# A change to a kernel

A Trainium2 kernel in raw Bass. Each change is traced through the code before it is run; then its result is given, and at the end why.

## The inputs

From the reference program:

~~~python
kernel_name = 'mk_macaron_d1_jaxref_r8_ac37a9'
_drawn_inputs = setup_inputs
def setup_inputs(seed: int=0):
    np.random.seed(seed)
    _w = jnp.asarray
    def _L0_attn_setup():
        import jax, jax.numpy as jnp
        import numpy as np
        D_MODEL = 128
        NUM_HEADS = 16
        D_K = D_MODEL // NUM_HEADS
        BATCH, SEQ = (2, 256)
        key = jax.random.key(seed)
        k = jax.random.split(key, 5)
        std = np.sqrt(2.0 / (D_MODEL + D_MODEL)).astype(np.float32)
        return {'x': jax.random.normal(k[0], (BATCH, SEQ, D_MODEL), dtype=jnp.float32), 'WQ': jax.random.normal(k[1], (D_MODEL, D_MODEL), dtype=jnp.float32) * std, 'WK': jax.random.normal(k[2], (D_MODEL, D_MODEL), dtype=jnp.float32) * std, 'WV': jax.random.normal(k[3], (D_MODEL, D_MODEL), dtype=jnp.float32) * std, 'WO': jax.random.normal(k[4], (D_MODEL, D_MODEL), dtype=jnp.float32) * std}
    _L0_attn_in = _L0_attn_setup()
    def _L0_ffn_setup():
        import jax, jax.numpy as jnp
        import numpy as np
        B, T, D, H, E, TOPK = (2, 256, 128, 256, 8, 2)
        key = jax.random.key(seed)
        ks = jax.random.split(key, 5)
        s_in = 1.0 / np.sqrt(D)
        s_hid = 1.0 / np.sqrt(H)
        return {'x': jax.random.normal(ks[0], (B, T, D), dtype=jnp.float32), 'gate_w': jax.random.normal(ks[1], (E, D), dtype=jnp.float32) * s_in, 'w1': jax.random.normal(ks[2], (E, H, D), dtype=jnp.float32) * s_in, 'w2': jax.random.normal(ks[3], (E, D, H), dtype=jnp.float32) * s_hid, 'w3': jax.random.normal(ks[4], (E, H, D), dtype=jnp.float32) * s_in}
    _L0_ffn_in = _L0_ffn_setup()
    _d = {'L0_attn_x': _L0_attn_in['x'], 'L0_attn_WQ': _L0_attn_in['WQ'], 'L0_attn_WK': _L0_attn_in['WK'], 'L0_attn_WV': _L0_attn_in['WV'], 'L0_attn_WO': _L0_attn_in['WO'], 'L0_ffn_gate_w': _L0_ffn_in['gate_w'], 'L0_ffn_w1': _L0_ffn_in['w1'], 'L0_ffn_w2': _L0_ffn_in['w2'], 'L0_ffn_w3': _L0_ffn_in['w3']}
    _x0 = _d['L0_attn_x']
    _d['L0_attn_x'] = jax.random.normal(jax.random.fold_in(jax.random.key(seed), 1), (16, 256, 128), dtype=_x0.dtype)
    del _x0
    return _d
def setup_inputs(seed=0):
    import zlib
    import numpy as np
    out = dict(_drawn_inputs(seed))
    spreads = {}
    factors = {}
    for name, (base, spread) in spreads.items():
        noise = np.random.default_rng([zlib.crc32(name.encode()), seed]).standard_normal(out[name].shape)
        drawn = base * np.exp(spread * noise) if base else spread * noise
        out[name] = jnp.asarray(drawn.astype(out[name].dtype))
    for name, factor in factors.items():
        out[name] = (out[name] * factor).astype(out[name].dtype)
    return out
~~~

## The kernel

This version passes the check below. Parts that the changes do not touch are left out, as marked.

~~~python
from contextlib import ExitStack
import numpy as np
import concourse.bass as bass
from concourse import mybir
F32 = mybir.dt.float32
F16 = mybir.dt.float16
BF16 = mybir.dt.bfloat16
I32 = mybir.dt.int32
ALU = mybir.AluOpType
ACT = mybir.ActivationFunctionType
AX = mybir.AxisListType
P = 128
D = 128
SEQ = 256
HEADS, DK = 16, 8
# ... lines 16 to 21 left out
PAIRS = 8
HALF = 64
PARTS = 5
S_COLS = PARTS * HALF
# ... lines 26 to 59 left out
D_S = 1
# ... lines 61 to 65 left out
def done(n, depth=0):
    return n + 1 + depth
def build_macaron(nc, x_in, w_up1, w_up3, w_down, w_small, out, batches):
    groups = batches * SEQ // GTOK
    assert groups == GROUPS and batches == 2 * GROUPS
    rows = [n * SLOTS for n in NT]
    sorted_x = [nc.dram_tensor(f"sorted_x{k}", (rows[k], 2 * D), F16, kind="Internal").ap() for k in range(SETS)]
    qk_rows = [nc.dram_tensor(f"qk_rows{k}", (P, 4, GTOK), F16, kind="Internal").ap() for k in range(2)]
    sorted_y = [nc.dram_tensor(f"sorted_y{k}", (rows[k], D), F32, kind="Internal").ap() for k in range(SETS)]
    ctx = ExitStack()
    with ctx:
        def sb(name, shape, dt):
            return ctx.enter_context(nc.sbuf_tensor(name, shape, dt))
        def sem(name):
            return ctx.enter_context(nc.semaphore(name))
        X = sb("X", [P, groups * TILES * D], F32)
        w1h = sb("w1h", [P, E * HID], F16)
        w1l = sb("w1l", [P, E * HID], F16)
        w3h = sb("w3h", [P, E * HID], F16)
        w3l = sb("w3l", [P, E * HID], F16)
        w2h = sb("w2h", [P, CHUNKS * D], F16)
        w2l = sb("w2l", [P, CHUNKS * D], F16)
        NSMALL = 4 * D + E
        wsh = sb("wsh", [P, NSMALL], F16)
        wsl = sb("wsl", [P, NSMALL], F16)
        wsmall_f = sb("wsmall_f", [P, NSMALL], F32)
        ident = sb("ident", [P, P], F32)
        ident_h = sb("ident_h", [P, P], F16)
        ident_b = sb("ident_b", [P, P], BF16)
        causal = sb("causal", [P, 2, P], BF16)
        causal_t = sb("causal_t", [P, 2, P + HALF], BF16)
        rank = sb("rank", [P, ALL, E], F32)
        earlier = sb("earlier", [P, P], BF16)
        ones_b = sb("ones_b", [P, P], BF16)
        zeros = sb("zeros", [P, 2 * D], F16)
        ones_h = sb("ones_h", [P, 2 * D], F16)
        value_row = sb("value_row", [P, 2 * D // 32, 32], F32)
        bounds = sb("bounds", [P, E, ETILES], F32)
        before = sb("before", [P, E, E], F32)
        tile_no = sb("tile_no", [P, NTMAX, E - 1], F32)
        stats = sb("stats", [P, TILES, 6], F32)
        meanvar = sb("meanvar", [P, TILES, 2], F32)
        var_eps = sb("var_eps", [P, TILES], F32)
        minus_half = sb("minus_half", [P, TILES], F32)
        rstd = sb("rstd", [P, TILES], F32)
        xn = sb("xn", [P, TILES, D], F32)
        xh = sb("xh", [P, 2, GTOK], F16)
        xl = sb("xl", [P, 2, GTOK], F16)
        r_stats = sb("r_stats", [P, GROUPS, TILES, 6], F32)
        r_meanvar = sb("r_meanvar", [P, GROUPS, TILES, 2], F32)
        r_var_eps = sb("r_var_eps", [P, GROUPS, TILES], F32)
        r_rstd = sb("r_rstd", [P, GROUPS, TILES], F32)
        r_shift = sb("r_shift", [P, GROUPS, TILES], F32)
        r_xn = sb("r_xn", [P, 2, TILES, D], F32)
        warm = sb("warm", [P, 2], F32)
        xs = sb("xs", [P, ALL, 2 * D], F16)
        xth = sb("xth", [P, 2, 2, GTOK], F16)
        logit = sb("logit", [P, ALL, E], F32)
        masked = sb("masked", [P, ALL, E], F32)
        score = sb("score", [P, ALL, E], F32)
        hot1 = sb("hot1", [P, ALL, E], F32)
        hot2 = sb("hot2", [P, ALL, E], F32)
        comb = sb("comb", [P, max(DT), E], F32)
        top = sb("top", [P, 6, ALL], F32)
        chosen = sb("chosen", [P, RTMAX + 1, E], BF16)
        over = sb("over", [P, E, ETILES], F32)
        ntiles = sb("ntiles", [P, E], F32)
        shares = sb("shares", [P, E, E], F32)
        start = sb("start", [P, E], F32)
        passed = sb("passed", [P, NTMAX, E - 1], F32)
        expert = sb("expert", [P, NTMAX], F32)
        woffset = sb("woffset", [P, SETS, NTMAX + 1], I32)
        place = sb("place", [P, RTMAX, E], F32)
        rowf = sb("rowf", [P, 2, RTMAX], F32)
        row = sb("row", [P, SETS, 2, RTMAX], I32)
        weight = sb("weight", [P, 2, 2, ALL], F32)
        yg = sb("yg", [P, D_YG, 2, D], F32)
        qksplit = sb("qksplit", [P, 2, 4, GTOK], F16)
# ... lines 144 to 151 stand in the diff
        pt = pt_flat[:, :].rearrange("p (a b) -> p a b", a=D_PT)
        ot = sb("ot", [P, 2, HG, SEQ], F32)
        rden = sb("rden", [P, 2, HEADS], F32)
        on = sb("on", [P, 2, D], F32)
        oh = sb("oh", [P, SEQ], F16)
        ol = sb("ol", [P, SEQ], F16)
        wstage = zc[:, :, :, :, :].rearrange("p a b c d -> p (a b c d)").bitcast(F32)[:, 0:12 * 512]\
            .rearrange("p (k n) -> p k n", n=512)
        taken = [0]
        def part_of(n, shape, dt=F16):
            size = n * int(np.prod(shape)) // (1 if dt is F32 else 2)
            cols = pt_flat[:, taken[0]:taken[0] + size]
            taken[0] += size
            assert taken[0] <= D_PT * 3 * 512
            if dt is not F32:
                cols = cols.bitcast(dt)
            if len(shape) == 1:
                return cols.rearrange("p (n a) -> p n a", n=n)
            return cols.rearrange("p (n a b) -> p n a b", n=n, a=shape[0])
        silu = part_of(D_H, [2 * SLOTS], F32)
        prod = part_of(D_H, [2 * SLOTS], F32)
        hidh = part_of(D_HID, [2 * SLOTS])
        hidl = part_of(D_HID, [2 * SLOTS])
        xd = part_of(2, [2, SLOTS])
        yw = ot[:, :, :, :].rearrange("p a b c -> p (a b c)")[:, 0:D_YW * 2 * D].rearrange("p (n a) -> p n a", n=D_YW)
        xt_first = part_of(D_XT, [2, SLOTS])
        xt_second = qksplit[:, :, :, :].rearrange("p a b c -> p (a b c)")[:, 0:D_XT * 2 * SLOTS]\
            .rearrange("p (n a b) -> p n a b", n=D_XT, a=2)
        bank = ctx.enter_context(nc.psum_tensor("bank", [P, 8, 512], F32))
        B_H1, B_H3, B_T = 0, 2, 5
        B_Y = 4, 7
        B_S, B_ST, B_O = 0, 2, 5
        B_M0, B_M1 = 6, 7
        t_bank = bank[:, B_T, 0:SLOTS].bitcast(F16)
        def y_half(n):
            return bank[:, B_Y[(n - (U_SECOND if n >= U_SECOND else 0)) % 2], 0:2 * D]
        def rt_bank(g):
            return bank[:, B_H1 + g % 2, :].bitcast(F16)
        def rg_bank(g):
            return bank[:, B_H3 + g % 2, 0:TILES * E]
        x_loaded = [sem(f"x_loaded{g}") for g in range(GROUPS)]
        small_loaded = sem("small_loaded")
        w_loaded = [sem(f"w_loaded{k}") for k in range(12)]
        w_hi = sem("w_hi")
        w_lo = sem("w_lo")
        consts = sem("consts")
        ln_stats = sem("ln_stats")
        ln_mean = sem("ln_mean")
        eps_added = sem("eps_added")
        rstd_done = sem("rstd_done")
        xn_done = sem("xn_done")
        m0_ready = sem("m0_ready")
        m0_hi = sem("m0_hi")
        m0_freed = sem("m0_freed")
        rt_ready = sem("rt_ready")
        rt_copied = sem("rt_copied")
        rg_ready = sem("rg_ready")
        rg_copied = sem("rg_copied")
        comb_done = sem("comb_done")
        y_added = sem("y_added")
        y_weighted = sem("y_weighted")
        h1_ready = sem("h1_ready")
        h3_ready = sem("h3_ready")
        silu_done = sem("silu_done")
        prod_done = sem("prod_done")
        hi_done = sem("hi_done")
        lo_done = sem("lo_done")
        y_ready = sem("y_ready")
        y_copied = sem("y_copied")
        t_ready = sem("t_ready")
        t_copied = sem("t_copied")
        r_stated = sem("r_stated")
        r_mean = sem("r_mean")
        r_eps_added = sem("r_eps_added")
        r_rstd_done = sem("r_rstd_done")
        r_shift_made = sem("r_shift_made")
        r_scaled = sem("r_scaled")
        r_xn_first = sem("r_xn_first")
        r_xn_done = sem("r_xn_done")
        xs_hi = sem("xs_hi")
        xs_lo = sem("xs_lo")
        gate_step = sem("gate_step")
        gate_diff = sem("gate_diff")
        gate_tanh = sem("gate_tanh")
        hot_done = sem("hot_done")
        rows_done = sem("rows_done")
        tiles_done = sem("tiles_done")
        zeroed = [sem(f"zeroed{k}") for k in range(SETS)]
        scattered = [sem(f"scattered{k}") for k in range(SETS)]
        xt_loaded = [sem(f"xt_loaded{k}") for k in range(2 * D_XT)]
        y_stored = [sem(f"y_stored{k}") for k in range(D_IO)]
        gathered = [sem(f"gathered{k}") for k in range(D_YG)]
        x_sum = sem("x_sum")
# ... lines 245 to 250 stand in the diff
        exp_done = sem("exp_done")
        pv_done = sem("pv_done")
        o_copied = sem("o_copied")
        m1_ready = sem("m1_ready")
        m1_freed = sem("m1_freed")
        oh_done = sem("oh_done")
        ol_done = sem("ol_done")
        rden_done = sem("rden_done")
        on_done = sem("on_done")
        x_attn = sem("x_attn")
        qk_stored = sem("qk_stored")
        zc_done = [sem("zc_done0"), sem("zc_done1")]
        vaug_set = sem("vaug_set")
        zc_set = sem("zc_set")
        out_done = sem("out_done")
        held = sem("held")
        def hold(eng, what, value):
            eng.wait_ge(what, value)
            eng.sem_inc(held, 1)
        def no_use(eng, use, count):
            if count is m1_freed:
                eng.wait_ge(m1_freed, use)
                eng.wait_ge(m1_ready, use + 1)
            eng.sem_inc(count, 1)
        CONSTS = 22
        block = ctx.enter_context(nc.Block())
        M0_ATT = 2
        FIRST = 10
        ROUTED = FIRST
        assert batches == FIRST + 6
        def m0_route(g):
            return M0_ATT + (6 * g + 15 if g < 4 else (40, 43, 45, 48)[g - 4])
        M0_SUMS = 0, 1, M0_ATT + 37, M0_ATT + 47
        def m0_use(g, which=0):
            if g < 2 or g == 2 and which < 3:
                return M0_ATT + 4 * g + which
            if g == groups - 1:
                return M0_ATT + (36, 38, 39, 42)[which]
            return M0_ATT + 6 * g - 6 + which + (2 if which == 3 else 0)
        def y_place(s, i):
            k = Y_TILE[s] + i
            return k % D_IO, k // D_IO
        def stores(s, y):
            return (sum(NT[:s + 1]) + D_IO - 1 - y) // D_IO
        def x_place(s, i):
            k = Y_TILE[s] + i - (Y_SECOND if s >= SECOND else 0)
            ring, first = (xt_second, D_XT) if s >= SECOND else (xt_first, 0)
            return ring[:, k % D_XT], xt_loaded[first + k % D_XT], k // D_XT
        def tile_before(s, i):
            k = Y_TILE[s] + i - D_XT
            return None if k < (Y_SECOND if s >= SECOND else 0) else k + U_TILE[0]
        def block_end(k):
            p = 1 if k >= T_DENSE[1] else 0
            return U_DENSE[p] + E * (k - T_DENSE[p]) + E - 1
        EARLY = 2 * TILES
        ADD_STEPS = RT[1] // 2
        GATHERS = ([(0, t, k) for t in range(RT[0]) for k in range(2)],
                   [(s, t, k) for s in (2, 3) for t in range(RT[s]) for k in range(2)])
        def gather_unit(p, d):
            return U_TILE[3] + 2 + 9 * d // 13 if p else U_TILE[1] + 2 + 7 * d // 10
        assert gather_unit(0, 2 * EARLY - 1) + 2 * LAG < U_SECOND
        assert gather_unit(0, len(GATHERS[0]) - 1) < U_SECOND
        assert gather_unit(1, len(GATHERS[1]) - 1) + LAG < U_END
        def add_units(b):
            return [(1, 2 * b + v) for v in (0, 1)]
        def b_ok(b):
            return not isinstance(b, int) or b < batches
        def G_ok(g):
            return not isinstance(g, int) or g < groups
        AHEAD = 4
        def score_bank(b, q, u):
            k = AHEAD + u
            seq, pos = (b + 1, q + 1) if k < PAIRS else (b + 2, q + 2)
            return None if isinstance(seq, int) and seq >= batches else (seq, pos, k % PAIRS)
# ... lines 325 to 332 left out
        def _(sp):
            xv = x_in.rearrange("(t p) d -> p t d", p=P)
            Xv = X[:, :].rearrange("p (t d) -> p t d", d=D)
# ... lines 336 to 373 left out
            def keep_products(g, par):
                hold(sp, m0_freed, m0_use(g, 2) + 1)
                for half in range(2):
                    if not isinstance(g, int) or g > 1:
                        hold(sp, zc_done[half], 48 * (g - 1))
                sp.dma_start(qk_rows[par], qksplit[:, par]).then_inc(qk_stored, 16)
            def stack(g, par, half):
                hold(sp, qk_stored, 16 * (g + 1))
                if not isinstance(g, int) or g > 1:
                    hold(sp, st_ready, done(PAIRS * (2 * g - 3) + 4 * half + 3))
                src = qk_rows[par].rearrange("(h i) c t -> i c h t", i=2 * DK)
                pairs = slice(4 * half, 4 * half + 4)
                for r, parts in enumerate((slice(1, 3), slice(1, 4, 2), slice(0, 3, 2))):
                    for side in range(2):
                        part = (parts.start, (parts.start + (parts.step or 1)))[side]
                        sp.dma_start(zc[r:P:8, par, side, pairs, :], src[:, part, pairs, :])\
                            .then_inc(zc_done[half], 16)
            def place_max(b, q):
                hold(sp, m1_freed, (max_use(b - 1) + 1) if not isinstance(b, int) or b > 0 else 1)
                e = q % 2
                for a in range(2):
                    r = HALF * (a + 1) - 1
                    sp.dma_start(zc[r:r + 1, (q // 2) % 2, 0, :, e * SEQ:(e + 1) * SEQ],
                                 negmax_t[a:HEADS:2, q % 2, :]).then_inc(m_placed, 16)
# ... lines 398 to 459 left out
        def _(pool):
            ps = nc.gpsimd
            ps.memset(zeros[:, :], 0.0).then_inc(consts, 1)
            ps.memset(minus_half[:, :], -0.5).then_inc(consts, 1)
            ps.memset(ident[:, :], 0.0).then_inc(consts, 1)
            pool.wait_ge(consts, 3)
            ps.affine_select(out=ident[:, :], in_=ident[:, :], compare_op=ALU.not_equal, fill=1.0, base=0,
                             pattern=[[-1, P]], channel_multiplier=1).then_inc(consts, 1)
            pool.wait_ge(consts, 4)
            ps.tensor_copy(ident_h[:, :], ident[:, :]).then_inc(consts, 1)
            ps.tensor_copy(ident_b[:, :], ident[:, :]).then_inc(consts, 1)
            def routing_constants():
                ps.iota(rank[:, :, :], pattern=[[0, ALL], [-1, E]], base=E, channel_multiplier=0,
                        allow_small_or_imprecise_dtypes=True).then_inc(consts, 1)
                ps.memset(ones_b[:, :], 1.0).then_inc(consts, 1)
                ps.memset(earlier[:, :], 1.0).then_inc(consts, 1)
                ps.memset(chosen[:, RTMAX, :], 0.0).then_inc(consts, 1)
                ps.memset(before[:, :, :], 1.0).then_inc(consts, 1)
                ps.iota(bounds[:, :, :], pattern=[[0, E], [SLOTS, ETILES]], base=0, channel_multiplier=0,
                        allow_small_or_imprecise_dtypes=True).then_inc(consts, 1)
                ps.iota(tile_no[:, :, :], pattern=[[1, NTMAX], [0, E - 1]], base=0, channel_multiplier=0,
                        allow_small_or_imprecise_dtypes=True).then_inc(consts, 1)
                pool.wait_ge(consts, 13)
                ps.affine_select(out=earlier[:, :], in_=earlier[:, :], compare_op=ALU.is_ge, fill=0.0,
                                 base=-1, pattern=[[1, P]], channel_multiplier=-1).then_inc(consts, 1)
                ps.affine_select(out=before[:, :, :], in_=before[:, :, :], compare_op=ALU.is_ge, fill=0.0,
                                 base=-1, pattern=[[1, E], [-1, E]], channel_multiplier=0).then_inc(consts, 1)
                ps.memset(ones_h[:, :], 1.0).then_inc(consts, 1)
                ps.memset(value_row[:, :, :], 0.0).then_inc(consts, 1)
                pool.wait_ge(consts, 17)
                ps.memset(value_row[:, :, DK:DK + 1], 1.0).then_inc(consts, 1)
            def masks():
                ps.memset(causal[:, :, :], 0.0).then_inc(consts, 1)
                ps.memset(causal_t[:, :, :], 0.0).then_inc(consts, 1)
                pool.wait_ge(consts, 20)
                ps.affine_select(out=causal[:, :, :], in_=causal[:, :, :], compare_op=ALU.is_ge, fill=NEG,
                                 base=0, pattern=[[0, 2], [-1, P]], channel_multiplier=1).then_inc(consts, 1)
                ps.affine_select(out=causal_t[:, :, :], in_=causal_t[:, :, :], compare_op=ALU.is_ge, fill=NEG,
                                 base=-HALF, pattern=[[0, 2], [1, P + HALF]], channel_multiplier=-1)\
                    .then_inc(consts, 1)
            def layer_norm(n):
                hold(pool, ln_mean, TILES * (n + 1))
                ps.tensor_scalar(var_eps[:, :], meanvar[:, :, 1], EPS, None, ALU.add).then_inc(eps_added, 1)
                pool.wait_ge(eps_added, done(n))
                ps.tensor_tensor(rstd[:, :], var_eps[:, :], minus_half[:, :], ALU.pow).then_inc(rstd_done, 1)
            def route_norm(s, g, buf):
                n = GROUPS * s + g
                hold(pool, r_mean, TILES * (n + 1))
                ps.tensor_scalar(r_var_eps[:, buf, :], r_meanvar[:, buf, :, 1], EPS, None, ALU.add)\
                    .then_inc(r_eps_added, 1)
                if s == 0:
                    ps.tensor_scalar(r_shift[:, buf, :], r_meanvar[:, buf, :, 0], -1.0, None, ALU.mult)\
                        .then_inc(r_shift_made, 1)
                pool.wait_ge(r_eps_added, done(n))
                ps.tensor_tensor(r_rstd[:, buf, :], r_var_eps[:, buf, :], minus_half[:, :], ALU.pow)\
                    .then_inc(r_rstd_done, 1)
                if s == 0:
                    pool.wait_ge(r_rstd_done, done(n))
                    pool.wait_ge(r_shift_made, n + 1)
                    ps.tensor_tensor(r_shift[:, buf, :], r_shift[:, buf, :], r_rstd[:, buf, :], ALU.mult)\
                        .then_inc(r_scaled, 1)
            FREE = 12
            def batch_pace(b, u):
                pool.wait_ge(st_ready, done(PAIRS * b + u))
            def first_pace(n):
                if n >= FREE:
                    pool.wait_ge(hi_done, done((n - FREE) * 7 // 10, D_H))
                elif n >= 4 and n % 2 == 0:
                    pool.wait_ge(rg_ready, min(GROUPS, 3 + n // 2))
            def scatter(s, t, pace=None, ks=range(2)):
                if t == 0 and 0 in ks:
                    pool.wait_ge(rows_done, s + 1)
                    pool.wait_ge(xs_lo, GROUPS * (s // SECOND) + -(-(R0[s] + RT[s]) // TILES))
                    pool.wait_ge(zeroed[s], 16)
                for k in ks:
                    if pace is not None:
                        pace(2 * t + k)
                    ps.indirect_dma_start(
                        out=sorted_x[s],
                        out_offset=bass.IndirectOffsetOnAxis(ap=row[:, s, k, t:t + 1], axis=0),
                        in_=xs[:, R0[s] + t, :], in_offset=None).then_inc(scattered[s], 16)
            def gather(s, t, ks=range(2)):
                if t == 0 and 0 in ks:
                    for y in range(D_IO):
                        pool.wait_ge(y_stored[y], 16 + 16 * stores(s, y))
                a = A_TILE[s] + t
                if a >= D_YG:
                    pool.wait_ge(x_sum, 2 * (a - D_YG + 1))
                for k in ks:
                    ps.indirect_dma_start(
                        out=yg[:, a % D_YG, k, :], out_offset=None, in_=sorted_y[s],
                        in_offset=bass.IndirectOffsetOnAxis(ap=row[:, s, k, t:t + 1], axis=0))\
                        .then_inc(gathered[a % D_YG], 16)
            routing_constants()
            for g in range(GROUPS):
                route_norm(0, g, g)
            for t in range(RT[0]):
                scatter(0, t, first_pace)
            for t in range(RT[1]):
                scatter(1, t, lambda n: first_pace(2 * RT[0] + n))
            masks()
            for d, (s, t, k) in enumerate(GATHERS[0]):
                pool.wait_ge(y_ready, done(gather_unit(0, d), D_HID))
                gather(s, t, [k])
# ... lines 564 to 571 stand in the diff
                for slot in range(PAIRS):
                    if slot == 3 and scores:
                        clamp(b + 1, q + 1)
                    if slot == 2 and q % 2 == 0 and ln:
                        layer_norm(G + 2)
                    if gathers and slot in (0, 1, 4, 5):
                        batch_pace(b, slot)
                        gather(*gathers[slot // 4], [slot % 2])
                    if slot == 1 and route is not None:
                        route_norm(1, *route)
                    for n, u in enumerate(moments):
                        if u == slot:
                            batch_pace(b, u)
                            scatter(2, (first + n) // 2, ks=[(first + n) % 2])
            clamp(0, 0)
            sent = 0
            for b in range(batches):
                moments = () if b <= ROUTED else (3, 4, 5, 6, 7) if b == ROUTED + 1 \
                    else (0, 1, 2, 4, 5, 6, 7) if b + 1 < batches else (0, 1, 2, 3, 4, 5)
                step(b, b % 4, b // 2, scores=b + 1 < batches, ln=b // 2 + 2 < groups,
                     gathers=add_units(b) if b < ADD_STEPS else (),
                     route=(b // 2 - 1, b // 2 % 2) if b % 2 and b > 1 else None, scatters=(sent, moments))
                sent += len(moments)
            route_norm(1, GROUPS - 1, GROUPS % 2)
            assert sent == 2 * RT[2]
            for d in range(2 * RT[3]):
                pool.wait_ge(hi_done, done(U_TILE[2] + LAG + 6 * d // 10, D_H))
                scatter(3, d // 2, ks=[d % 2])
            for d, (s, t, k) in enumerate(GATHERS[1]):
                pool.wait_ge(y_ready, done(gather_unit(1, d), D_HID))
                gather(s, t, [k])
        @block.scalar
        def _(act):
            s_ = nc.scalar
            act.sem_inc(silu_done, D_H)
            act.sem_inc(hi_done, D_H)
            act.sem_inc(y_copied, D_Y)
            for q in range(D_IO):
                act.sem_inc(y_stored[q], 16)
            act.sem_inc(exp_done, D_ST)
            act.sem_inc(o_copied, D_O)
            act.wait_ge(small_loaded, 16)
            s_.activation(wsh[:, :], wsmall_f[:, :], ACT.Copy, scale=WSCALE).then_inc(w_hi, 1)
            def x_high(use, par):
                act.wait_ge(m0_ready, done(use))
                s_.activation(xh[:, par, :], bank[:, B_M0, :], ACT.Copy).then_inc(m0_hi, 1)
            def normalise_first(g):
                act.wait_ge(r_scaled, g + 1)
                if g >= 2:
                    act.wait_ge(xs_lo, g - 1)
                for t in range(TILES):
                    s_.activation(r_xn[:, g % 2, t, :], X[:, (TILES * g + t) * D:(TILES * g + t + 1) * D], ACT.Identity,
                                  bias=r_shift[:, g, t:t + 1], scale=r_rstd[:, g, t:t + 1])\
                        .then_inc(r_xn_first, 1)
            def rows_high(s, g):
                if s == 0:
                    act.wait_ge(r_xn_first, TILES * (g + 1))
                else:
                    act.wait_ge(r_xn_done, TILES * (g + 1))
                s_.activation(xs[:, bass.ds(TILES * g, TILES), 0:D], r_xn[:, g % 2], ACT.Copy)\
                    .then_inc(xs_hi, 1)
            def transposed_first(g):
                act.wait_ge(rt_ready, g + 1)
                if g >= 2:
                    act.wait_ge(rg_ready, g - 1)
                s_.activation(xth[:, g % 2].rearrange("p a b -> p (a b)"), rt_bank(g), ACT.Copy)\
                    .then_inc(rt_copied, 1)
            def transposed(g):
                act.wait_ge(m0_ready, done(m0_route(g)))
                s_.activation(xth[:, 0].rearrange("p a b -> p (a b)"), bank[:, B_M0, :].bitcast(F16),
                              ACT.Copy).then_inc(m0_freed, 1)
            def tanh(n, t0, count):
                act.wait_ge(gate_diff, n + 1)
# ... lines 645 to 739 left out
            def max_copy(b, q, use):
# ... lines 741 to 743 left out
                s_.activation(negmax_t[0:HEADS, q % 2, :], bank[0:HEADS, B_M1, 0:SEQ], ACT.Copy).then_inc(m1_freed, 1)
# ... lines 745 to 747 left out
            def step(b, q, G, prev=True, route=None):
                for u in range(PAIRS):
# ... lines 750 to 752 left out
                    act.wait_ge(st_ready, done(PAIRS * b + u))
# ... lines 754 to 823 left out
        def _(dve):
# ... lines 825 to 828 left out
            dve.sem_inc(s_reduced, D_S)
# ... lines 830 to 832 left out
            def x_tile(t, n=1):
                return X[:, bass.ds(t * D, n * D)]
            def ln_stat(n, t, tile):
                v_.bn_stats(stats[:, t, :], x_tile(tile)).then_inc(ln_stats, 1)
            def ln_mean_of(n, t):
                hold(dve, ln_stats, TILES * n + t + 1)
# ... lines 839 to 853 left out
            def row_means(s, g, buf):
                for t in range(TILES):
                    hold(dve, r_stated, TILES * (GROUPS * s + g) + t + 1)
# ... lines 857 to 888 left out
            def first(src, peak, which, hot, t0, n):
                ts = slice(t0, t0 + n)
                link(v_.tensor_reduce(top[:, peak, ts], src[:, ts, :], AX.X, ALU.max))
                link(v_.tensor_tensor(score[:, ts, :], src[:, ts, :], bc(top[:, peak, ts], n), ALU.is_equal))
                link(v_.tensor_tensor(score[:, ts, :], score[:, ts, :], rank[:, ts, :], ALU.mult))
                link(v_.tensor_reduce(top[:, which, ts], score[:, ts, :], AX.X, ALU.max))
# ... lines 895 to 897 left out
            def second(t0, n, s=None):
                ts = slice(t0, t0 + n)
# ... lines 900 to 902 left out
                if s is not None:
                    routed = slice(R0[s], R0[s] + RT[s])
# ... lines 905 to 908 left out
            def places(s):
# ... lines 910 to 914 left out
                link(v_.tensor_reduce(ntiles[:, :], over[:, :, :], AX.X, ALU.add))
                link(v_.tensor_tensor(shares[:, :, :], ntiles[:, :].unsqueeze(1).broadcast_to([P, E, E]),
                                      before[:, :, :], ALU.mult))
                link(v_.tensor_reduce(start[:, :], shares[:, :, :], AX.X, ALU.add))
# ... lines 919 to 922 left out
            def rows_of_tokens(s):
                n = RT[s]
                dve.wait_ge(m0_freed, M0_SUMS[s] + 1)
                for k, hot in enumerate((hot1, hot2)):
                    link(v_.tensor_tensor(score[:, 0:n, :], hot[:, R0[s]:R0[s] + n, :], place[:, 0:n, :], ALU.mult))
                    link(v_.tensor_reduce(rowf[:, k, 0:n], score[:, 0:n, :], AX.X, ALU.add))
                v_.tensor_scalar(row[:, s, :, 0:n], rowf[:, :, 0:n], 1.0, None, ALU.mult).then_inc(rows_done, 1)
            def tile_experts(s):
# ... lines 931 to 934 left out
                link(v_.tensor_reduce(expert[:, 0:n], passed[:, 0:n, :], AX.X, ALU.add))
                v_.tensor_scalar(woffset[:, s, 0:n], expert[:, 0:n], float(HID), None, ALU.mult)\
                    .then_inc(tiles_done, 1)
            def weights(use, p, t0, n):
                ts = slice(t0, t0 + n)
# ... lines 940 to 944 left out
            def combine(p):
                n = DT[p]
                ts, cs = slice(D0[p], D0[p] + n), slice(0, n)
# ... lines 948 to 989 left out
                        n = U_DENSE[p] + E * m + e
                        if n + LAG < U_END:
                            product(n + LAG)
                        if n + LAG - 1 < U_END:
                            low_part(n + LAG - 1)
                        weighted_add(p, m, e)
                        beside(n)
            def weight_low(k):
                cols = slice(k * 512, (k + 1) * 512)
                for n, (hi, lo) in enumerate(((w1h, w1l), (w3h, w3l), (w2h, w2l))):
                    dve.wait_ge(w_hi, 2 + 3 * k + n)
                    v_.scalar_tensor_tensor(lo[:, cols], wstage[:, 3 * k + n, :], WSCALE, hi[:, cols],
                                            ALU.mult, ALU.subtract).then_inc(w_lo, 1)
            def statistics_first(g):
                dve.wait_ge(x_loaded[g], 16)
                statistics(0, g, g)
            for g in range(4):
                statistics_first(g)
            for g in range(GROUPS):
                if g >= 2:
                    logits_first(g - 2)
                if g == 5:
                    dve.wait_ge(rg_copied, 4)
                    dve.wait_ge(consts, 15)
                    highest(0, R0[1])
                    second(0, R0[1], 0)
                rows_low(0, g)
                if g < 2:
                    statistics_first(4 + g)
                if g == 2:
                    statistics_first(6)
                    statistics_first(7)
                if g == 5:
                    places(0)
                    rows_of_tokens(0)
                    weight_low(0)
                if g == 6:
                    weights(0, 0, 0, R0[1])
                    combine(0)
            weight_low(1)
            tile_experts(0)
            logits_first(GROUPS - 2)
            logits_first(GROUPS - 1)
            product(0)
            product(1)
            low_part(0)
            weight_low(2)
            product(2)
            low_part(1)
            def second_set(n):
                if n == 1:
                    weight_low(3)
                if n == 3:
                    dve.wait_ge(rg_copied, GROUPS)
                    highest(R0[1], RT[1])
                if n == 4:
                    second(R0[1], RT[1], 1)
                if n == 6:
                    places(1)
                if n == 7:
                    rows_of_tokens(1)
                if n == 9:
                    tile_experts(1)
                if n == 10:
                    weights(1, 0, R0[1], RT[1])
            dense(0, second_set)
            def q_low(G, par):
                dve.wait_ge(m0_hi, done(3 * G + 1))
                v_.scalar_tensor_tensor(qksplit[:, par, 0, :], bank[:, B_M0, :], 1.0 / WSCALE,
                                        qksplit[:, par, 1, :], ALU.mult, ALU.subtract).then_inc(m0_freed, 1)
            def k_low(G, par):
                dve.wait_ge(m0_hi, done(3 * G + 2))
                v_.scalar_tensor_tensor(qksplit[:, par, 3, :], bank[:, B_M0, :], 1.0 / WSCALE,
# ... lines 1063 to 1080 stand in the diff
                dve.wait_ge(m1_ready, done(use))
                v_.reciprocal(rden[:, qb, :], view[:, :, DK]).then_inc(rden_done, 1)
                dve.wait_ge(rden_done, 2 * (b - 1) + qb + 1)
                v_.tensor_tensor(on[:, qb, :].rearrange("p (h d) -> p h d", d=DK), view[:, :, 0:DK],
                                 rden[:, qb, :].unsqueeze(2).broadcast_to([P, HEADS, DK]), ALU.mult)\
                    .then_inc(m1_freed, 1)
            def o_low(b):
                dve.wait_ge(oh_done, b)
                v_.tensor_tensor(ol[:, :], bank[:, B_M1, 0:SEQ], oh[:, :], ALU.subtract).then_inc(m1_freed, 1)
            def x_add(b, u0, tail=False):
                dve.wait_ge(m1_ready, done(u0 + (3 if tail else 4)))
                v_.scalar_tensor_tensor(x_tile(2 * (b - 1), 2), bank[:, B_M1, 0:2 * D], 1.0 / WSCALE,
                                        x_tile(2 * (b - 1), 2), ALU.mult, ALU.add).then_inc(m1_freed, 1)
            def step(b, q, G, prev=True, adds=(), route=None, buf=None):
                odd = q % 2 == 1
                for k in range(PAIRS):
                    ahead = score_bank(b, q, k)
                    if ahead is not None:
                        row_max(*ahead)
                    if k == 3 and b_ok(b + 1):
                        combine_max(b + 1, q + 1)
                    if prev and k == 1:
                        o_norm(b, m1_use(b), 0)
                    if prev and k == 3:
                        o_norm(b, m1_use(b), 1)
                    if prev and k == 6:
                        o_low(b)
                    if odd and G_ok(G + 2):
                        if k == 2:
                            q_low(G + 2, (q // 2) % 2)
                        if k == 4:
                            k_low(G + 2, (q // 2) % 2)
                    if k in (5, 7) and adds:
                        add(*adds[k // 7])
                    if route is not None:
                        if k == 0:
                            dve.wait_ge(m1_freed, m1_use(b - 1) + 5)
                            row_stats(route, buf, range(TILES))
                            row_means(1, route, buf)
                        if k == 2:
                            normalise_rows(route, buf, range(2))
                        if k == 3:
                            normalise_rows(route, buf, range(2, TILES))
                        if k == 5:
                            rows_low(1, route)
                        if k == 7:
                            logits(route)
                    if b == ROUTED:
                        if k == 2:
                            dve.wait_ge(m0_freed, m0_route(3) + 2)
                            highest(R0[2], RT[2])
                        if k == 5:
                            second(R0[2], RT[2], 2)
                    if b == ROUTED + 1:
                        if k == 0:
                            places(2)
                        if k == 1:
                            rows_of_tokens(2)
                        if k == 6:
                            tile_experts(2)
                        if k == 7:
                            weights(2, 1, R0[2], RT[2])
                    if q % 2 == 0 and G_ok(G + 2):
                        n = G + 2
                        tile = TILES * (G + 2)
                        if k == 0:
                            for t in range(TILES):
                                ln_stat(n, t, tile + t)
                        if k == 1:
                            for t in range(TILES):
                                ln_mean_of(n, t)
                        if k == 4:
# ... lines 1153 to 1196 left out
            for k in range(PAIRS):
# ... lines 1198 to 1247 left out
        def _(pe):
# ... lines 1249 to 1270 left out
            def gates(into, buf):
                gate = slice(4 * D, 4 * D + E)
# ... lines 1273 to 1338 left out
            def dense_up(p, m, e, between=None):
# ... lines 1340 to 1343 left out
                for ready, read, b0, wh, wl in ((h1_ready, silu_done, B_H1, w1h, w1l),
                                                (h3_ready, prod_done, B_H3, w3h, w3l)):
                    pe.wait_ge(read, freed(n))
                    for c in range(2):
                        cols = slice(e * HID + c * P, e * HID + (c + 1) * P)
# ... lines 1349 to 1367 left out
            def down(n, offset):
                q = n % D_HID
                toks = [[slice(c * SLOTS + u * P, c * SLOTS + (u + 1) * P) for c in range(2)] for u in range(2)]
# ... lines 1371 to 1446 left out
            WQ, WK, WV, WO = (slice(k * D, (k + 1) * D) for k in range(4))
            def project(G, par, which):
# ... lines 1449 to 1453 left out
                else:
                    for t in range(TILES):
                        toks = slice(t * P, (t + 1) * P)
# ... lines 1457 to 1459 left out
            def side(a):
                return slice(HALF * a, HALF * (a + 1))
            def score_quarter(g, n):
                return ((0, 0), (3, HALF))[n] if g == 0 else ((1, 0), (2, 2 * HALF))[n]
            def score_products(b, q, u, G_z=None, b0=B_S, spare=0):
# ... lines 1465 to 1467 left out
                if not spare or PAIRS * b + u > spare:
                    pe.wait_ge(s_reduced, freed(PAIRS * b + u) - spare)
                for n in range(2):
                    for a in range(2):
                        rows = slice(HALF * a, HALF * (a + 1) - 1)
                        for g in range(2):
                            quarter, c0 = score_quarter(g, n)
                            keys = HALF * (quarter + 1)
                            q0 = e * SEQ + HALF * quarter
                            t_.matmul(bank[side(g), b0 + a, c0:c0 + keys], zc[rows, par, 0, u, q0:q0 + HALF],
# ... lines 1478 to 1483 left out
            def score_masks(b0=B_S):
                for a in range(2):
                    own = causal[side(a), :, HALF * a:HALF * (a + 1)]
                    for g in range(2):
                        parts = bank[side(g), b0 + a, 0:S_COLS].rearrange("p (s k) -> p s k", k=HALF)
                        last = t_.matmul(parts[:, g:PARTS:4 - g, :], one(a), own,
                                         start=False, stop=True, skip_group_check=True)
                last.then_inc(s_ready, 1)
            def score_t_products(b, q, u):
# ... lines 1493 to 1495 left out
                pe.wait_ge(exp_done, freed(PAIRS * b + u))
                for kb in range(2):
                    k0 = e * SEQ + kb * P
                    for a in range(2):
                        for g in range(2):
                            t_.matmul(bank[side(g), B_ST + a, kb * SEQ:SEQ + kb * P],
                                      zc[side(a), par, 1, u, k0 + HALF * g:k0 + HALF * (g + 1)],
                                      zc[side(a), par, 0, u, k0:(e + 1) * SEQ],
                                      start=kb == 0, stop=False, skip_group_check=True)
            def score_t_masks():
                for a in range(2):
                    t_.matmul(causal_ends(bank[side(0), B_ST + a, 0:384])[:, :, 0:HALF], one(a),
                              causal_t[side(a), :, HALF * (a + 1):HALF * a + P], start=False, stop=True, skip_group_check=True)
                    last = t_.matmul(causal_ends(bank[side(1), B_ST + a, 0:384]), one(a), causal_t[side(a), :, HALF * a:HALF * a + P],
                                     start=False, stop=True, skip_group_check=True)
                last.then_inc(st_ready, 1)
            def max_transpose(b, q, use):
# ... lines 1513 to 1515 left out
                dst = bank[0:HEADS, B_M1, 0:SEQ]
                t_.matmul(dst[:, 0:P], negmax_h[:, q % 2, 0, :], ident_h[:, :], start=True, stop=True)
                t_.matmul(dst[:, P:P + HALF], negmax_h[:, q % 2, 1, :], ident_h[:, HALF:P], start=True, stop=True)
                t_.matmul(dst[:, P + HALF:SEQ], negmax_h[:, q % 2, 1, :], ident_h[:, 0:HALF], start=True, stop=True)\
# ... lines 1520 to 1550 left out
            def o_project(use):
                pe.wait_ge(m1_freed, use)
                for qb in range(2):
                    toks = slice(qb * P, (qb + 1) * P)
                    last = split_product(bank[:, B_M1, toks], oh[:, toks], ol[:, toks], wsh[:, WO], wsl[:, WO])
                last.then_inc(m1_ready, 1)
            def step(b, q, G, prev=True, route=None):
                par = (q // 2 + 1) % 2
                for u in range(PAIRS):
# ... lines 1560 to 1615 left out
            for k in range(PAIRS):
# ... lines 1617 to 1630 left out
            pe.wait_ge(exp_done, done(PAIRS * batches - 1, D_ST))
# ... lines 1632 to 1668 left out
~~~

## The check

Each version is built for the chip and then run in the instruction-level simulator with its race detector on. The run must end, and the outputs must be finite and agree with the reference within bounds. A version can fail by a data race, a semaphore race, a deadlock, NaN or inf, wrong values, a read of memory that it has not written, or a refusal by the build. The simulator fills memory that was never written with NaN and refuses most reads of bytes that still belong to an earlier tile.

## Change 1, to the kernel above

~~~diff
--- before.py
+++ after.py
@@ -144,8 +144,7 @@
         zc = sb("zc", [P, 2, 2, PAIRS, GTOK], F16)
         yb = sb("yb", [P, D_IO, 2, D], F32)
         vaug = sb("vaug", [P, 2, TILES, HEADS, 32], F32)
-        negmax = sb("negmax", [P, 2, PAIRS, 2, PARTS], F32)
-        peak = sb("peak", [P, 2, 2, HEADS], F32)
+        negmax = sb("negmax", [P, 2, PAIRS, 2, PARTS + 1], F32)
         negmax_h = sb("negmax_h", [P, 2, 2, HEADS], F16)
         negmax_t = sb("negmax_t", [P, 2, SEQ], F16)
         pt_flat = sb("pt", [P, D_PT * 3 * 512], F32)
@@ -245,6 +244,7 @@
         s_ready = sem("s_ready")
         s_reduced = sem("s_reduced")
         m_combined = sem("m_combined")
+        m_joined = sem("m_joined")
         clamp_done = sem("clamp_done")
         m_placed = sem("m_placed")
         st_ready = sem("st_ready")
@@ -564,8 +564,15 @@
                 if d in (14, 20):
                     layer_norm(d // 20)
             def clamp(b, q):
-                hold(pool, m_combined, 4 * (b + 1))
-                ps.tensor_scalar(negmax_h[:, q % 2], peak[:, q % 2],
+                part = negmax[:, q % 2].rearrange("p h a s -> p s (h a)")
+                lower, upper = slice(0, HALF), slice(HALF, P)
+                hold(pool, s_reduced, done(PAIRS * b + PAIRS - 1, D_S))
+                ps.tensor_tensor(part[upper, 0, :], part[upper, 0, :], part[upper, 1, :], ALU.min).then_inc(m_joined, 1)
+                hold(pool, m_combined, done(b))
+                ps.tensor_tensor(part[lower, PARTS, :], part[lower, PARTS, :], part[lower, 1, :], ALU.min)\
+                    .then_inc(m_joined, 1)
+                pool.wait_ge(m_joined, 2 * (b + 1))
+                ps.tensor_scalar(negmax_h[:, q % 2], part[:, 0:PARTS + 1:PARTS, :],
                                  -MLIMIT, MLIMIT, ALU.max, ALU.min).then_inc(clamp_done, 1)
             def step(b, q, G, scores=True, ln=True, gathers=(), route=None, scatters=(None, ())):
                 first, moments = scatters
@@ -1063,18 +1070,13 @@
                                         qksplit[:, par, 2, :], ALU.mult, ALU.subtract).then_inc(m0_freed, 1)
             def row_max(b, q, k, b0=B_S):
                 dve.wait_ge(s_ready, done(PAIRS * b + k))
-                v_.tensor_reduce(negmax[:, q % 2, k],
+                v_.tensor_reduce(negmax[:, q % 2, k, :, 0:PARTS],
                                  bank[:, b0:b0 + 2, 0:S_COLS].rearrange("p a (s k) -> p a s k", k=HALF),
                                  AX.X, ALU.max, negate=True).then_inc(s_reduced, 1)
             def combine_max(b, q):
                 dve.wait_ge(s_reduced, done(PAIRS * b + PAIRS - 1, D_S))
-                lower, upper = slice(0, HALF), slice(HALF, P)
                 part = negmax[:, q % 2].rearrange("p h a s -> p (h a) s")
-                v_.tensor_copy(peak[lower, q % 2, 0, :], part[lower, :, 0]).then_inc(m_combined, 1)
-                v_.tensor_reduce(peak[lower, q % 2, 1, :], part[lower, :, 1:5], AX.X, ALU.min).then_inc(m_combined, 1)
-                v_.tensor_tensor(peak[upper, q % 2, 0, :], part[upper, :, 0], part[upper, :, 1], ALU.min)\
-                    .then_inc(m_combined, 1)
-                v_.tensor_reduce(peak[upper, q % 2, 1, :], part[upper, :, 2:5], AX.X, ALU.min).then_inc(m_combined, 1)
+                v_.tensor_reduce(part[:, :, PARTS], part[:, :, 2:PARTS], AX.X, ALU.min).then_inc(m_combined, 1)
             def o_norm(b, u0, qb):
                 use = u0 + qb
                 view = bank[:, B_M1, :].rearrange("p (h r) -> p h r", r=32)
~~~

### Trace

1. Hunks in order.
 - Buffers: `negmax` becomes [P, 2, PAIRS, 2, 6]; `peak` is removed.
 - A semaphore `m_joined` is added.
 - Pool `clamp`: waits for `s_reduced`, takes a min on the upper 64 partitions in slot 0, waits for `m_combined` at `done(b)`, takes a min on the lower 64 in slot 5, waits for `m_joined`, then clamps slots 0 and 5 into `negmax_h`.
 - DVE `row_max`: the output is sliced to `0:PARTS`.
 - DVE `combine_max`: four instructions become one reduce of slots 2..4 into slot 5, with one `m_combined` increment.

2. Space and names. `negmax` grows from 2\*8\*2\*5\*4 = 640 to 768 bytes per partition, and `peak` gave up 2\*2\*16\*4 = 256, so the net is 128 bytes less. The printed users of `peak` were `combine_max` and `clamp`, both rewritten; the `peak` in `first(src, peak, which, ...)` is a parameter. Whether left-out lines name the buffer cannot be seen. One more semaphore is small against the 256 on the core, of which some are reserved, though the exact total cannot be formed here.

3. Does the new split compute the same minima?
 - Old lower half: result 0 was slot 0; result 1 was the min of slots 1..4.
 - Old upper half: result 0 was min(0, 1); result 1 was the min of 2..4.
 - New: the DVE puts min(2, 3, 4) in slot 5 on all 128 partitions.
 - Lower: slot 5 becomes min(slot 5, slot 1) = min(1..4), and slot 0 is untouched.
 - Upper: slot 0 becomes min(0, 1), and slot 5 stays min(2..4).
 All four agree. Slice `0:PARTS + 1:PARTS` is 0:6:5, which picks 0 and 5 in that order, matching index 0 and 1 of `negmax_h[:, q % 2]`.

4. Layout. `"p h a s -> p s (h a)"` has element steps s = 1, a = 6, h = 12, so (h a) merges into 16 entries of step 6. Head order is 2h + a, the same as the old `"p (h a) s"`. The clamp input is [128, 2, 16] and the output [128, 2, 16]. The `row_max` output `negmax[:, q % 2, k, :, 0:PARTS]` is [128, 2, 5], and its reduced input [128, 2, 5, 64] covers S_COLS = 320. The reduce takes [128, 16, 3] into [128, 16]. Shapes hold.

5. Operand rules. Pool's operands are all `negmax` and `negmax_h`, which are SBUF; nothing on Pool touches PSUM. In each join both inputs and the output start on the same partition (64, or 0). Dim 0 carries the partitions, and later dims step within 768 bytes. The DVE reduce has one SBUF input, so no pair of inputs in different quadrants arises. Float32 elements sit at multiples of 4.

6. Is every slot written before it is read? Slots 0..4 of pair k come from `row_max(b, q, k)`. Slot 5 has exactly one first writer, the reduce in `combine_max`, over all partitions and 16 heads. Pool reads slot 5 only after `hold(pool, m_combined, done(b))`. For b = 0 that is 1, for b = 7 it is 8, for b = 15 it is 16, each matching one increment per batch. `combine_max` is called for b + 1 under `b_ok(b + 1)`; the call for batch 0 lies in left-out prologue lines, but its old four increments were needed by `clamp(0, 0)`, so it exists.

7. The first join: `hold(pool, s_reduced, done(PAIRS * b + PAIRS - 1, D_S))`. With `done(n, depth) = n + 1 + depth`, b = 0 gives 9, b = 7 gives 65, b = 15 gives 129. The DVE starts with `dve.sem_inc(s_reduced, D_S)`, that is 1, and each `row_max` adds 1, so 9 means all eight pairs of batch 0. The DVE queue is strict FIFO, and `row_max` takes pairs in order: prologue, then `score_bank` with k = 4..11. A count of 9 cannot be met by a later pair. No other printed increment touches `s_reduced`.

8. Can the first join collide with the DVE reduce, both running after `s_reduced`? Pool reads slots 0 and 1 and writes slot 0 on the upper half. The DVE reads 2, 3, 4 and writes 5. For each head the element sets {0, 1} and {2..5} are disjoint, so although the ranges interleave at a 24-byte pitch, no byte is shared. The second join does touch slot 5, but after `m_combined`.

9. Pool against itself. The clamp reads upper slot 0 and lower slot 5, the outputs of both joins. `pool.wait_ge(m_joined, 2 * (b + 1))` gives 2 at b = 0, 16 at b = 7 and 32 at b = 15, and both joins increment once per clamp. The GPSIMD page says consecutive Pool instructions need such a completion wait where cores cross; here it stands anyway. Upper slot 5 is covered by `m_combined`, and lower slot 0 by `s_reduced`.

10. Reuse is the new hazard: Pool now reads and writes `negmax` itself, where formerly only the DVE did. What stops `row_max` of batch b + 2 from overwriting parity q % 2 while `clamp(b, q)` still works?
 - `score_bank(b, q, 4)` has k = 8, so step b at k = 4 does `row_max(b + 2, q + 2, 0)`. For b = 0 that is batch 2 writing the buffer of batch 0.
 - It waits for `s_ready` at `done(PAIRS * (b + 2))`, set by the PE's masks for that pair.
 - The PE issues those within step b, beside the transposed scores of batch b. `score_t_products` reads `zc[side(a), par, 0, ...]`, including rows 63 and 127, which `place_max` fills from `negmax_t`.
 - `negmax_t` comes from `max_copy`, that from `max_transpose`, and that reads `negmax_h`, written by the clamp.
 The clamp is Pool's last access and follows the joins' completion. Its `clamp_done` increment must precede the max transpose of batch b, hence the PE's later scores, hence `s_ready`. The exact waits in `max_transpose` are left out, but the unchanged read of `negmax_h` needs one, and `clamp_done` still rises once per batch.

11. Slot 5's reuse: `combine_max(b + 2)` waits for the `s_reduced` of batch b + 2, after that batch's `row_max`, so it is behind the same chain. Pool's join of batch b + 2 comes after its own earlier clamp.

12. Deadlock? `clamp(b + 1, q + 1)` stands at Pool's slot 3 as before. Its added wait for `s_reduced` is also what `combine_max` waited for before incrementing `m_combined`, so Pool depends on nothing new. The DVE waits for neither `m_joined` nor Pool here. Printed code has no other wait on `m_combined`, so dropping from 4 increments to 1 strands nobody visible.

13. Forecast: the arithmetic, counts and shapes are expected to hold, and the version should pass. The riskiest new access is Pool's in-place join on `negmax` against `row_max` of two batches later. It is closed by `dve.wait_ge(s_ready, done(PAIRS * b + k))`, reached through `clamp_done` and the PE's order. The remaining doubt is the left-out PE lines.

Verdict before the run: it passes the check (chance of passing: 88 in 100).

### Result

The version was refused by the build.

~~~text
AssertionError: tensor_tensor on nc.gpsimd: min with in0 dt.float32, in1 dt.float32 and out dt.float32 has no Pool-engine datapath: with a floating-point out the Pool engine runs only pow, or add, subtract and mult on floating-point inputs (neuron-cc: NCC_IBIR766 "the Pool engine only supports pow/add/subtract/mult for float TensorTensor", or NCC_IXCG966 / NCC_IXCG083 when in0 is a 32- or 64-bit integer); use nc.vector.tensor_tensor
  line 1668, in kernel: build_macaron(nc, *args, out, batches)
  line 459, in build_macaron: @block.gpsimd
  line 593, in _: clamp(0, 0)
[cut]
~~~

## Trying a fix

The message says that a Pool `tensor_tensor` with `min` on dt.float32 inputs and a dt.float32 output has no datapath: with a floating-point output Pool runs only pow, add, subtract and mult. Its traceback, cut at the end, goes through `clamp(0, 0)`. Change 1 put two such instructions there: the `ALU.min` join of slots 0 and 1 on the upper half, which is built first, and that of slots `PARTS` and 1 on the lower half. The clamp itself is a `tensor_scalar`, as in the passing kernel. A repair can run both minima on Vector. Since the lower join reads slot 5, it needs the completion of the reduce that writes it. `combine_max` is the place, as it already waits for `s_reduced`. Pool then needs only `m_joined`, while slot 5, the single reduce and the removal of `peak` stay.

~~~diff
--- before.py
+++ after.py
@@ -566,11 +566,5 @@
             def clamp(b, q):
                 part = negmax[:, q % 2].rearrange("p h a s -> p s (h a)")
-                lower, upper = slice(0, HALF), slice(HALF, P)
-                hold(pool, s_reduced, done(PAIRS * b + PAIRS - 1, D_S))
-                ps.tensor_tensor(part[upper, 0, :], part[upper, 0, :], part[upper, 1, :], ALU.min).then_inc(m_joined, 1)
-                hold(pool, m_combined, done(b))
-                ps.tensor_tensor(part[lower, PARTS, :], part[lower, PARTS, :], part[lower, 1, :], ALU.min)\
-                    .then_inc(m_joined, 1)
-                pool.wait_ge(m_joined, 2 * (b + 1))
+                hold(pool, m_joined, 2 * (b + 1))
                 ps.tensor_scalar(negmax_h[:, q % 2], part[:, 0:PARTS + 1:PARTS, :],
                                  -MLIMIT, MLIMIT, ALU.max, ALU.min).then_inc(clamp_done, 1)
@@ -1077,5 +1071,10 @@
                 dve.wait_ge(s_reduced, done(PAIRS * b + PAIRS - 1, D_S))
                 part = negmax[:, q % 2].rearrange("p h a s -> p (h a) s")
+                lower, upper = slice(0, HALF), slice(HALF, P)
                 v_.tensor_reduce(part[:, :, PARTS], part[:, :, 2:PARTS], AX.X, ALU.min).then_inc(m_combined, 1)
+                v_.tensor_tensor(part[upper, :, 0], part[upper, :, 0], part[upper, :, 1], ALU.min).then_inc(m_joined, 1)
+                dve.wait_ge(m_combined, done(b))
+                v_.tensor_tensor(part[lower, :, PARTS], part[lower, :, PARTS], part[lower, :, 1], ALU.min)\
+                    .then_inc(m_joined, 1)
             def o_norm(b, u0, qb):
                 use = u0 + qb
~~~

Both minima now run on Vector. The reduce raises `m_combined` to b + 1 before the lower join, and the joins raise `m_joined` to 2 * (b + 1), which also covers the reduce for the clamp. Vector waits only for its own earlier instruction, so no cycle arises. The remaining risk is the clamp's strided view of `negmax` and its reuse two batches later, behind left-out waits of the PE; both look sound, so a pass is likely. Chance of passing: 88 in 100.

The patched version passed the check.

The run confirms that the build accepts both joins on Vector and that the waits through `m_joined` suffice in the simulator; the patched version was not run on a chip. The patch cures the fault. It gives up the joins on Pool and any overlap they had with Vector, whose queue now also holds a wait for its own reduce. `negmax` with slot 5, the single reduce and the removal of `peak` stay.

## Why change 1 failed

The rule that decides the case comes from the message: on Pool, a `tensor_tensor` with a floating-point output is limited to a short list of operations, and `min` is not on it. Before the change, `combine_max` took these minima on the vector engine, and Pool only clamped with a `tensor_scalar`, another instruction form, which the passing kernel already used with `ALU.max, ALU.min`.

On a chip. The build refuses this version, so no program exists and nothing reaches a chip.

The trace in hindsight. Step 5 is where the fault was missed, though what it states holds: "Operand rules. Pool's operands are all `negmax` and `negmax_h`, which are SBUF". It checked memory, start partition and alignment, and left the pair of engine and operation unexamined, together with the instruction form and dtype.

The printed code gave a warning: every other printed Pool `tensor_tensor` uses `ALU.pow` or `ALU.mult`, while `min` in `tensor_tensor` form stood on the vector engine, in the old `combine_max`. This contrast raises the question; the message's rule answers it.

The minima of step 3 and the counts of steps 6, 7 and 9 recount correctly, but they concern a program that was never built. Step 13 named a reuse hazard as the main risk and so ranked an ordering question above legality. Its forecast of a pass was false, and its remaining doubt, the left-out PE lines, was misplaced: the refused instruction is printed in the diff. The ordering of Pool's in-place joins was never run. The patched version, which passed, keeps only the clamp's read of `negmax` on Pool.

To carry over. When a change moves an elementwise operation from the vector engine to Pool, check the operation against the instruction form and dtype: a `tensor_tensor` with floating-point inputs and output there takes only pow, add, subtract and mult, even where a `tensor_scalar` with min or max is accepted.
